# A change to a kernel

A Trainium2 kernel in Tile for eight cores. Each change is traced through the code before it is run; then its result is given, and at the end why.

## The inputs

From the reference program:

~~~python
kernel_name = 'mk_flamingo_gated_d2_seqx_r2_693188'
~~~

The reference program's inputs, by name, type and shape, before any split over the cores:

~~~text
x: bfloat16 [2, 2048, 512]
ctx_768: bfloat16 [2, 128, 384]
g_xattn: bfloat16 [2]
g_ffn: bfloat16 [2]
L0_xattn_Wq: bfloat16 [512, 512]
L0_xattn_bq: bfloat16 [512]
L0_xattn_Wkv: bfloat16 [1024, 384]
L0_xattn_bkv: bfloat16 [1024]
L0_xattn_Wo: bfloat16 [512, 512]
L0_xattn_bo: bfloat16 [512]
L0_ffn_w_router: bfloat16 [512]
L0_ffn_W_qkv: bfloat16 [1536, 512]
L0_ffn_W_out: bfloat16 [512, 512]
L0_ffn_g1: bfloat16 [512]
L0_ffn_g2: bfloat16 [512]
L0_ffn_W1: bfloat16 [1365, 512]
L0_ffn_W2: bfloat16 [1365, 512]
L0_ffn_W3: bfloat16 [512, 1365]
L1_xattn_Wq: bfloat16 [512, 1024]
L1_xattn_Wk: bfloat16 [384, 1024]
L1_xattn_Wv: bfloat16 [384, 1024]
L1_xattn_Wo: bfloat16 [1024, 512]
L1_xattn_bo: bfloat16 [512]
L1_ffn_w1: bfloat16 [2048, 512]
L1_ffn_conv_w: bfloat16 [2048, 1, 3]
L1_ffn_conv_b: bfloat16 [2048]
L1_ffn_w2: bfloat16 [512, 2048]
~~~

## The kernel

This version passes the check below. Parts that the changes do not touch are left out, as marked.

~~~python
import numpy as np
import ml_dtypes
import concourse.bass as bass
from concourse import mybir
from concourse.libnrt import PhysicalAddress
from concourse.masks import make_identity
from concourse.replica_groups import get_dma_mask_from_physical, logical_to_physical_core_id
F32, BF, I16 = mybir.dt.float32, mybir.dt.bfloat16, mybir.dt.int16
ALU = mybir.AluOpType
ACT = mybir.ActivationFunctionType
AX = mybir.AxisListType
GROUP = [list(range(8))]
TINY = 1.2e-38
NEG = -1.0e30
ALL8 = ("core_a", "core_b", "hbm")
def input_shard_spec():
    return {
        "x": ("core_a", ("core_b", "hbm"), None),
        "ctx_768": ("core_a", None, None),
        "L0_ffn_W_qkv": (ALL8, None),
        "L0_ffn_W_out": (ALL8, None),
        "L1_ffn_w1": (ALL8, None),
        "L1_ffn_w2": (None, ALL8),
    }
# ... lines 25 to 45 left out
def _causal_table():
    t = np.zeros((8, 128, 256), np.float32)
    for c in range(8):
        q = 64 * (c % 4) + np.arange(128) % 64
        t[c] = np.where(np.arange(256)[None, :] <= q[:, None], 0.0, NEG)
    return t.reshape(8 * 128, 256).astype(ml_dtypes.bfloat16)
def _const_table():
    ind0 = np.zeros((128, 4, 128), np.float32)
    ind1 = np.zeros((128, 8, 128), np.float32)
    for j in range(4):
        for e in range(4):
            ind0[32 * j + e, e] = -1.0
    for j in range(2):
        for e in range(8):
            ind1[64 * j + e, e] = -1.0
    return np.concatenate([ind0.reshape(128, -1), ind1.reshape(128, -1)], 1).astype(ml_dtypes.bfloat16)
def kernel(tc, ins, outs):
    nc = tc.nc
    ins = {k: v[:] for k, v in ins.items()}
    V, S, G, PE = nc.vector, nc.scalar, nc.gpsimd, nc.tensor
# ... lines 66 to 70 left out
    if True:
# ... lines 72 to 77 left out
        def pb(shape, dt=F32):
            return psB.tile(shape, dt, name="pb", tag="B")
        def pvv(shape, dt=F32):
            return psV.tile(shape, dt, name="pv", tag="V")
        def pt_(shape, dt=F32):
            return psT.tile(shape, dt, name="pt", tag="T")
        turn = [0]
        def pm_(shape, dt=F32):
            turn[0] = (turn[0] + 1) % 6
            return (pb, pvv, pb, pvv, pb, pt_)[turn[0]](shape, dt)
        def pc(shape, dt=F32):
            return psC.tile(shape, dt, name="pc", tag="C")
        flip = [0]
        def evac(o, i):
            flip[0] ^= 1
            if flip[0]:
                V.tensor_copy(o, i)
            else:
                S.copy(o, i)
    cst_d = nc.inline_tensor(_const_table(), name="cst_tab")
    tab_d = nc.inline_tensor(_core_table(), name="core_tab")
    cau_d = nc.inline_tensor(_causal_table(), name="causal_tab")
    def body(fast):
        x_sb = wk.tile([128, 4, 512], BF, name="x_sb", tag="xs")
        nc.sync.dma_start(out=x_sb[:], in_=ins["x"][0].rearrange("(t p) d -> p t d", p=128))
        ctx_sb = cp.tile([128, 384], BF, name="ctx_sb")
        nc.scalar.dma_start(out=ctx_sb[:], in_=ins["ctx_768"][0])
        l0n = wk.tile([128, 7168], BF, name="l0n", tag="A")
# ... lines 106 to 110 left out
        cst = cp.tile([128, 1536], BF, name="cst")
        ind0 = cst[:, 0:512].rearrange("p (e c) -> p e c", e=4)
        ind1 = cst[:, 512:1536].rearrange("p (e c) -> p e c", e=8)
        tab = cp.tile([128, 72], F32, name="tab")
        nc.sync.dma_start(out=tab[:], in_=tab_d[bass.ds(pid * 128, 128), :])
        cau = cp.tile([128, 256], BF, name="cau")
        vec = cp.tile([32, 128], BF, name="vec")
# ... lines 118 to 123 left out
        bv_row = wk.tile([1, 512], BF, name="bv_row", tag="hs")
        nc.scalar.dma_start(out=bv_row[:].rearrange("o (t j d) -> o t j d", t=4, j=4), in_=bkv_v[1].unsqueeze(0))
        bo0 = wk.tile([1, 512], BF, name="bo0", tag="rr")
        bo1 = cp.tile([1, 512], BF, name="bo1")
        cwn = cp.tile([16, 384], BF, name="cwn")
        gsb = cp.tile([128, 4], BF, name="gsb")
        wr_bc = cp.tile([128, 512], BF, name="wr_bc")
        w12n = wk.tile([128, 2, 1024], BF, name="w12n", tag="x1b")
        w1n = w12n[:, 0, :].rearrange("p (a d) -> p a d", a=2)
        w2n = w12n[:, 1, :].rearrange("p (a d) -> p a d", a=4)
        n2 = wk.tile([128, 2304], BF, name="n2", tag="att", bufs=2)
# ... lines 135 to 137 left out
        n1 = wk.tile([128, 2048], BF, name="n1", tag="att", bufs=2)
# ... lines 139 to 147 left out
        wk1 = wk.tile([128, 3, 1024], BF, name="wk1", tag="kvA")
        nc.sync.dma_start(out=wk1[:], in_=ins["L1_xattn_Wk"].rearrange("(t p) e -> p t e", p=128))
        wv1 = wk.tile([128, 3, 1024], BF, name="wv1", tag="kvB")
# ... lines 151 to 153 left out
        wqo1 = wk.tile([128, 8192], BF, name="wqo1", tag="E")
# ... lines 155 to 160 left out
        idb = cp.tile([128, 128], BF, name="idb")
        make_identity(nc, idb[:])
        idf = cp.tile([128, 128], F32, name="idf")
        make_identity(nc, idf[:])
        ones = cp.tile([128, 128], BF, name="ones")
        V.memset(ones[:], 1.0)
        onesf = cp.tile([128, 128], F32, name="onesf")
        V.memset(onesf[:], 1.0)
        tri = cp.tile([128, 128], F32, name="tri")
# ... lines 170 to 172 left out
        iot = cp.tile([128, 256], BF, name="iot")
# ... lines 174 to 180 left out
        mxp = cp.tile([128, 4, 128], BF, name="mxp")
        V.memset(mxp[:], 0.0)
        mxp1 = mxp
        mhalf = cp.tile([128, 4], F32, name="mhalf")
        V.memset(mhalf[:], -0.5)
        def rsq(out_ap, in_ap):
            G.tensor_tensor(out_ap, in_ap, mhalf[0:in_ap.shape[0], 0:in_ap.shape[1]], ALU.pow)
        def rstd_of(var_ap, shape, eps, name):
            w = wk.tile([shape[0], 2, shape[1]], F32, name=name + "r")
            G.tensor_scalar(w[:, 0, :], var_ap, eps, None, ALU.add)
            rsq(w[:, 1, :], w[:, 0, :])
            return w[:, 1, :]
        def stats(xt, P, n, name):
            st = wk.tile([P, n, 6], F32, name=name + "st")
            mv = wk.tile([P, n, 2], F32, name=name + "mv")
            for t in range(n):
                V.bn_stats(st[:, t, :], xt[:, t, :])
                V.bn_aggr(mv[:, t, :], st[:, t, :])
            return mv
        def to_T(src, n, name, ev=evac):
            dst = wk.tile([128, 4, n * 128], BF, name=name, tag="uT")
            for t in range(n):
                p = pm_([128, 4, 128], BF)
                for d in range(4):
                    PE.transpose(p[:, d, :], src[:, t, d * 128:(d + 1) * 128], idb[:])
                ev(dst[:, :, t * 128:(t + 1) * 128], p[:])
            return dst
        l0t = wk.tile([128, 7168], BF, name="l0t", tag="C")
        def wT(src, nrow, ncol, dst):
            for r in range(0, nrow, 2):
                nn = min(2, nrow - r)
                p = pm_([128, ncol, nn * 128], BF)
                for i in range(nn):
                    for c in range(ncol):
                        PE.transpose(p[:, c, i * 128:(i + 1) * 128], src[:, r + i, c * 128:(c + 1) * 128], idb[:])
                evac(dst[:, :, r * 128:(r + nn) * 128], p[:])
            return dst
# ... lines 218 to 221 left out
        u0 = wk.tile([128, 4, 512], BF, name="u0", tag="ub")
# ... lines 223 to 227 left out
        cT = cp.tile([128, 3, 128], BF, name="cT")
# ... lines 229 to 240 left out
        tg = cp.tile([128, 4], F32, name="tg")
# ... lines 242 to 245 left out
        vt = cp.tile([128, 32], F32, name="vt")
# ... lines 247 to 251 left out
        cwT = cp.tile([128, 3, 16], F32, name="cwT")
        V.tensor_copy(cwT[:], cwT_ps[:])
        sc0 = float(1.0 / np.sqrt(32.0))
        kT0 = wk.tile([128, 16, 128], BF, name="kT0", tag="ub")
# ... lines 256 to 261 left out
        v0 = wk.tile([128, 16, 33], BF, name="v0", tag="v0")
# ... lines 263 to 269 left out
        qT0 = [wk.tile([128, 512], BF, name="qT0", tag="qo", bufs=8) for _ in range(4)]
# ... lines 271 to 275 left out
        def exchange(o, i, how, pat, stream=None):
            with tc.collective(replica_groups=GROUP, shared_outs=[o], sems=1, stream=stream) as cc:
                inc = cc.remote_dma_broadcast_einops(o, i, remote_sem=cc.sems[0], **{how: pat})
                cc.wait_inc(cc.sems[0], inc, acquire=[o])
        wqo = wk.tile([128, 8192], BF, name="wqo", tag="B")
        wqkvT = wqo[:, 0:6144].rearrange("p (t c) -> p t c", t=4)
        woutT = wqo[:, 6144:8192].rearrange("p (t c) -> p t c", t=4)
        fw2T = wk.tile([128, 4, 1456], BF, name="fw2T", tag="D")
        fw3T = wk.tile([91, 16, 512], BF, name="fw3T", tag="A")
        fw1T = wk.tile([128, 4, 1456], BF, name="fw1T", tag="C")
        shr = wk.tile([128, 768 + 256 + 728 * 2 + 1024], BF, name="shr", tag="m4b")
# ... lines 287 to 319 left out
        def send_weights(grp):
            with tc.collective(replica_groups=GROUP, shared_outs=[g[0] for g in grp], sems=len(grp), stream="w" if fast else None) as cc:
                incs = [cc.remote_dma_broadcast_einops(o, i, remote_sem=cc.sems[k], repeat=pat) for k, (o, i, pat) in enumerate(grp)]
                for k, g in enumerate(grp):
                    cc.wait_inc(cc.sems[k], incs[k], acquire=[g[0]])
        send_weights(groups[0])
        if fast:
            send_weights(groups[1])
        nwsum = wk.tile([128, 1], F32, name="nwsum")
        V.reduce_sum(nwsum[:], wr_bc[:], AX.X)
        V.tensor_scalar(nwsum[:], nwsum[:], -1.0, None, ALU.mult)
        wsum = wk.tile([128, 2], F32, name="wsum")
        V.tensor_reduce(wsum[:, 0:1], w1n, AX.XY, ALU.add, apply_absolute_value=True)
        V.tensor_reduce(wsum[:, 1:2], w2n, AX.XY, ALU.add, apply_absolute_value=True)
        wsa = wk.tile([128, 8, 2], F32, name="wsa")
        exchange(wsa[:], wsum[:], "repeat", "R p f -> S p R f", stream="q" if fast else None)
        early.close()
        rcs = cp.tile([128, 2, 64], F32, name="rcs")
        def attention(qT, kT, v, dh, ind, mxt, name):
            oT = []
            nj, ne = 128 // dh, 16 * dh // 128
            if not fast:
                maxT = wk.tile([128, 512], BF, name=name + "maxT", tag="maxT")
                pm = pt_([128, 512], BF)
                for t in range(4):
# ... lines 345 to 354 left out
                    PE.transpose(pm[:, t * 128:(t + 1) * 128], mxt[:, t, :], idb[:])
                    yield oT
                S.copy(maxT[:], pm[:, :])
            gc = 4 * dh // 128
            def scores(g):
                att = wk.tile([128, 4, 512], BF, name=name + "att", tag="att", bufs=2)
                for i in range(4):
# ... lines 362 to 364 left out
                    if dh == 32:
                        PE.matmul(p[:, :], lhsT=kT[:, e * 4 + j, :], rhs=qT[e][:, :], start=True, stop=fast)
                    else:
                        PE.matmul(p[:, :], lhsT=kT[js, e, :], rhs=qT[e][js, :], start=True, stop=fast)
                    if not fast:
                        PE.matmul(p[:, :], lhsT=ind[js, e, :], rhs=maxT[js, :], start=False, stop=True)
                    S.activation(att[:, i, :], p[:, :], ACT.Exp)
                return att
            def values(g, att, ts):
                ons = []
                for t in ts:
                    po = pvv([128, 4, dh + 1])
                    for i in range(4):
                        PE.matmul(po[:, i, :], lhsT=att[:, i, t * 128:(t + 1) * 128], rhs=v[:, g * 4 + i, :], start=True, stop=True)
                    rc = rcs[:, dh // 64, g * 16 + t * 4:g * 16 + t * 4 + 4].unsqueeze(2)
                    V.reciprocal(rc, po[:, :, dh:dh + 1])
                    on = wk.tile([128, 4, dh], BF, name=name + "on", tag="on", bufs=8)
                    V.tensor_tensor(on[:], po[:, :, 0:dh], rc.to_broadcast([128, 4, dh]), ALU.mult)
                    ons.append(on[:].rearrange("p h d -> p (h d)"))
                return ons
            def turned(ons):
                pt = pt_([128, gc, 512], BF)
                for t in range(4):
                    for c in range(gc):
                        PE.transpose(pt[:, c, t * 128:(t + 1) * 128], ons[t][:, c * 128:(c + 1) * 128], idb[:])
                o = wk.tile([128, gc, 512], BF, name=name + "oT", tag="oT", bufs=4)
                (evac if dh == 32 else S.copy)(o[:], pt[:])
                oT.extend(o[:, c, :] for c in range(gc))
            a = {}
            order = "s0 v0a s1 v0b s2 v1a t0 v1b s3 v2a" if dh == 32 else "s0 v0a s1 v0b v1a t0 v1b s2 s3 v2a"
            for step in (order + " v2b t1 t2 v3a v3b t3").split():
# ... lines 396 to 402 left out
                else:
                    a[g, "o"] += values(g, a.pop(g), (2, 3))
                yield oT
        for oT0 in attention(qT0, kT0, v0, 32, ind0, mxp, "a0"):
            pass
        x1 = cp.tile([128, 4, 512], F32, name="x1")
        for t in range(4):
            p = pm_([128, 512])
            for e in range(4):
                PE.matmul(p[:, :], lhsT=oT0[e][:, t * 128:(t + 1) * 128], rhs=wo0T[:, e, :], start=e == 0, stop=False)
            PE.matmul(p[:, :], lhsT=ones[0:1, :], rhs=bo0[:], start=False, stop=True)
            V.scalar_tensor_tensor(x1[:, t, :], p[:, :], tx0, x_sb[:, t, :], ALU.mult, ALU.add)
        x1b = wk.tile([128, 4, 512], BF, name="x1b", tag="kvA")
        S.copy(x1b[:], x1[:])
        sc1 = 0.125
        kT1 = cp.tile([128, 8, 128], BF, name="kT1")
        for ee in range(2):
            p = pm_([128, 4, 128])
            for i in range(4):
                e = ee * 4 + i
                for c in range(3):
                    PE.matmul(p[:, i, :], lhsT=wk1[:, c, e * 128:(e + 1) * 128], rhs=cT[:, c, :], start=c == 0, stop=c == 2)
            S.copy(kT1[:, ee * 4:ee * 4 + 4, :], p[:])
        v1 = cp.tile([128, 16, 65], BF, name="v1")
        V.memset(v1[:, :, 64:65], 1.0)
        for k in range(2):
            p = pm_([128, 512])
            for c in range(3):
                PE.matmul(p[:, :], lhsT=cT[:, c, :], rhs=wv1[:, c, k * 512:(k + 1) * 512], start=c == 0, stop=c == 2)
            S.copy(v1[:, k * 8:k * 8 + 8, 0:64], p[:, :].rearrange("p (h d) -> p h d", h=8))
        if not fast:
            send_weights(groups[1])
        mv1 = stats(x1, 128, 4, "ln1")
        r1 = rstd_of(mv1[:, :, 1], [128, 4], 1e-5, "ln1e")
        sown = cp.tile([128, 4], F32, name="sown")
        x2 = x1
        for t in range(4):
            jk = wk.tile([128, 512], F32, name="jk", tag="f512", bufs=3)
            V.tensor_tensor_reduce(jk[:], x1[:, t, :], wr_bc[:], 1.0, 0.0, ALU.mult, ALU.add, sown[:, t:t + 1])
        V.scalar_tensor_tensor(sown[:], mv1[:, :, 0], nwsum[:], sown[:], ALU.mult, ALU.add)
        V.tensor_tensor(sown[:], sown[:], r1, ALU.mult)
        sall = cp.tile([128, 8, 4], F32, name="sall")
        exchange(sall[:], sown[:], "repeat", "R p f -> S p R f")
        l2 = wk.tile([128, 6, 4], F32, name="l2")
        gr, kk, kv2, s2, nm, nb = (l2[:, i, :] for i in range(6))
        V.tensor_scalar(gr, r1, tf0, None, ALU.mult)
        V.tensor_scalar(kk, gr, 1.0, None, ALU.add)
        V.tensor_tensor(kv2, mv1[:, :, 1], kk, ALU.mult)
        V.tensor_tensor(kv2, kv2, kk, ALU.mult)
        G.tensor_scalar(kv2, kv2, 1e-5, None, ALU.add)
        rsq(s2, kv2)
        V.scalar_tensor_tensor(nb, mv1[:, :, 0], -1.0, gr, ALU.mult, ALU.mult)
        V.tensor_tensor(s2, s2, kk, ALU.mult)
        V.scalar_tensor_tensor(nm, mv1[:, :, 0], -1.0, s2, ALU.mult, ALU.mult)
        u2 = wk.tile([128, 4, 512], BF, name="u2", tag="ub")
        qT1 = [wk.tile([128, 512], BF, name="qT1", tag="qo", bufs=8) for _ in range(8)]
        sel = wk.tile([128, 4], F32, name="sel")
        def dense():
            u2T = wk.tile([128, 4, 512], BF, name="u2T", tag="uT")
            for t in range(4):
                S.activation(u2[:, t, :], x1[:, t, :], ACT.Identity, scale=s2[:, t:t + 1], bias=nm[:, t:t + 1])
                p = pb([128, 4, 128], BF)
                for d in range(4):
                    PE.transpose(p[:, d, :], u2[:, t, d * 128:(d + 1) * 128], idb[:])
                S.copy(u2T[:, :, t * 128:(t + 1) * 128], p[:])
                yield
            for e in range(8):
                p = pb([128, 512])
                for d in range(4):
                    PE.matmul(p[:, :], lhsT=wq1[:, d, e * 128:(e + 1) * 128], rhs=u2T[:, d, :], start=d == 0, stop=d == 3)
                S.mul(qT1[e][:], p[:, :], sc1)
                yield
            for k, oT1 in enumerate(attention(qT1, kT1, v1, 64, ind1, mxp1, "a1")):
                if k == 8:
                    for t in range(4):
                        G.tensor_scalar(x2[:, t, :], x1[:, t, :], kk[:, t:t + 1], nb[:, t:t + 1], ALU.mult, ALU.add)
                yield
            cf = wk.tile([128, 4], F32, name="cf")
            V.tensor_scalar(cf[:], sel[:], -1.0, 1.0, ALU.mult, ALU.add)
            V.tensor_scalar(cf[:], cf[:], tx1, None, ALU.mult)
            for t in range(4):
                p = pb([128, 512])
                for e in range(8):
                    PE.matmul(p[:, :], lhsT=oT1[e][:, t * 128:(t + 1) * 128], rhs=wo1[:, e, :], start=e == 0, stop=False)
                PE.matmul(p[:, :], lhsT=ones[0:1, :], rhs=bo1[:], start=False, stop=True)
                yield
                V.scalar_tensor_tensor(x2[:, t, :], p[:, :], cf[:, t:t + 1], x2[:, t, :], ALU.mult, ALU.add)
            yield
        dn = dense()
        def keep(n, pool=pt_):
            p = pool([128, 512])
            for _ in range(n):
                PE.matmul(p[:, :], lhsT=idb[:], rhs=cst[:, 0:512], start=True, stop=True)
        def fill(n):
            if fast:
                for _ in range(n):
                    next(dn, None)
        ms = contextlib.ExitStack()
        ms.enter_context(tc.manual_schedule(engines={mybir.EngineType.PE}))
        msd = contextlib.ExitStack()
        msd.enter_context(tc.manual_schedule(engines={mybir.EngineType.DVE}))
        if not fast:
            for _ in dn:
                pass
        sb_ps = pc([128, 512])
        for t in range(4):
            PE.transpose(sb_ps[:, t * 128:(t + 1) * 128], sown[:, t:t + 1].to_broadcast([128, 128]), idf[:])
        s_bc = wk.tile([128, 512], F32, name="s_bc", tag="sbc")
        V.tensor_copy(s_bc[:], sb_ps[:, :])
        rk = pc([128, 4])
        zr = wk.tile([1, 4], BF, name="zr")
        V.memset(zr[:], 0.0)
        PE.matmul(rk[:, :], lhsT=ones[0:1, :], rhs=zr[:], start=True, stop=False)
        def count(M):
            for i in range(4):
                PE.matmul(rk[:, i:i + 1], lhsT=M[:, i * 128:(i + 1) * 128], rhs=ones[:, 0:1], start=False, stop=False)
        nM = [0]
        def newM():
            nM[0] += 1
            if nM[0] % 2 or not fast:
                return wk.tile([128, 512], BF, name="M", tag="M", bufs=3)
            return wk.tile([128, 512], BF, name="M", tag="oT", bufs=4)
        for t in range(4):
            M = newM()
            if t > 0:
                V.tensor_scalar(M[:, 0:t * 128], s_bc[:, 0:t * 128], sown[:, t:t + 1], 0.0, ALU.subtract, ALU.is_lt)
            V.scalar_tensor_tensor(M[:, t * 128:(t + 1) * 128], s_bc[:, t * 128:(t + 1) * 128], sown[:, t:t + 1],
                                   tri[:], ALU.subtract, ALU.is_lt)
            if t < 3:
                V.tensor_scalar(M[:, (t + 1) * 128:], s_bc[:, (t + 1) * 128:], sown[:, t:t + 1], TINY, ALU.subtract, ALU.is_lt)
            count(M)
            fill(1)
            keep(1)
        sj = wk.tile([128, 16], F32, name="sj")
        V.tensor_copy(sj[:].rearrange("p (r t) -> p r t", r=4), sall[:, bass.ds(b4, 4), :])
        V.tensor_tensor(sj[:], sj[:], tab[:, 18:34], ALU.mult)
        V.tensor_tensor(sj[:], sj[:], tab[:, 34:50], ALU.add)
        for k in range(16):
            if k == 0:
                keep(2)
            if k in (1, 3, 5, 7, 9):
                fill(1)
            M = newM()
            V.tensor_scalar(M[:], s_bc[:], sj[:, k:k + 1], tab[:, 2 + k:3 + k], ALU.subtract, ALU.is_lt)
            count(M)
        PE.matmul(rk[:, :], lhsT=ones[0:1, :], rhs=zr[:], start=False, stop=True)
        P = wk.tile([128, 4, 256], BF, name="P", tag="P")
        for t in range(4):
            V.tensor_scalar(P[:, t, :], iot[:], rk[:, t:t + 1], None, ALU.is_equal)
        V.tensor_scalar(sel[:], rk[:, :], 256.0, None, ALU.is_lt)
        snd = wk.tile([128, 8, 4, 64], BF, name="snd", tag="kvB")
        for dd in range(2):
            p = pc([128, 2, 256])
            for i in range(2):
                d = dd * 2 + i
                for t in range(4):
                    PE.matmul(p[:, i, :], lhsT=x1b[:, t, d * 128:(d + 1) * 128], rhs=P[:, t, :], start=t == 0, stop=t == 3)
            pv = p[:].rearrange("p i (g s) -> p g i s", g=4)
            V.tensor_scalar(snd[:, 0:4, dd * 2:dd * 2 + 2, :], pv, tab[:, 0:1], None, ALU.mult)
            S.activation(snd[:, 4:8, dd * 2:dd * 2 + 2, :], pv, ACT.Copy, scale=tab[:, 1:2])
        rcv = wk.tile([128, 8, 4, 64], BF, name="rcv", tag="m4b")
        exchange(rcv[:].rearrange("p r d s -> p r (d s)"), snd[:].rearrange("p r d s -> p r (d s)"), "rearrange", "R p S f -> S p R f")
        ws2 = wk.tile([128, 2], F32, name="ws2")
        V.reduce_sum(ws2[:], wsa[:].rearrange("p r f -> p f r"), AX.X)
        p = pc([128, 2])
        PE.matmul(p[:, :], lhsT=onesf[:], rhs=ws2[:], start=True, stop=True)
        sw = cp.tile([128, 2], F32, name="sw")
        V.tensor_scalar(sw[:], p[:, :], 1.0 / (2048 * 512), 1e-5, ALU.mult, ALU.max)
        hsw = wk.tile([128, 2, 2], F32, name="hsw")
        V.tensor_scalar(hsw[:, 0, :], sw[:], 0.5, None, ALU.mult)
        V.tensor_scalar(hsw[:, 1, :], sw[:], -0.5, None, ALU.mult)
        wqs = [wk.tile([128, 1024], BF, name="wqb0", tag="f512", bufs=3), wk.tile([128, 1024], BF, name="wqb1", tag="sbc")]
        for k in range(2):
            a = wk.tile([128, 1024], BF, name="wqa", tag="f512", bufs=3)
            V.tensor_scalar(a[:], w12n[:, k, :], hsw[:, 1, k:k + 1], None, ALU.is_lt)
            if k == 0:
                V.scalar_tensor_tensor(wqs[k][:], w12n[:, k, :], hsw[:, 0, k:k + 1], a[:], ALU.is_gt, ALU.subtract)
        fill(3)
        rsm2 = wk.tile([128, 3, 256], BF, name="rsm2", tag="hb")
        rv = rcv[:, bass.ds(b4, 4), :, :].rearrange("p r d s -> p r (d s)")
        V.tensor_tensor(rsm2[:, 0:2, :], rv[:, 0:2, :], rv[:, 2:4, :], ALU.add)
        V.tensor_tensor(rsm2[:, 2, :], rsm2[:, 0, :], rsm2[:, 1, :], ALU.add)
        px = pc([64, 512], BF)
        for d in range(4):
            PE.transpose(px[:, d * 128:(d + 1) * 128], rsm2[:, 2, d * 64:(d + 1) * 64], idb[:])
        fill(1)
        x1s = wk.tile([64, 1, 512], F32, name="x1s")
        mvs = stats(px[:, :].unsqueeze(1), 64, 1, "lns")
        S.copy(x1s[:, 0, :], px[:, :])
        rs2w = wk.tile([64, 4], F32, name="rs2w")
        G.tensor_scalar(rs2w[:, 0:1], mvs[:, 0, 1:2], 1.0 + 1e-6, 1e-11, ALU.mult, ALU.add)
        G.tensor_scalar(rs2w[:, 1:2], mvs[:, 0, 1:2], 1e-5, None, ALU.add)
        rsq(rs2w[:, 2:4], rs2w[:, 0:2])
        V.scalar_tensor_tensor(wqs[1][:], w12n[:, 1, :], hsw[:, 0, 1:2], a[:], ALU.is_gt, ALU.subtract)
        s_w1 = wk.tile([128, 4, 256], BF, name="s_w1")
        p = pb([128, 4, 256], BF)
        for d in range(4):
            for a in range(2):
                PE.transpose(p[:, d, a * 128:(a + 1) * 128], wqs[0][:, a * 512 + d * 128:a * 512 + (d + 1) * 128], idb[:])
        S.copy(s_w1[:], p[:])
        s_w2 = wk.tile([128, 2, 512], BF, name="s_w2")
        p = pb([128, 2, 512], BF)
        for c in range(2):
            for d in range(4):
                PE.transpose(p[:, c, d * 128:(d + 1) * 128], wqs[1][:, d * 256 + c * 128:d * 256 + (c + 1) * 128], idb[:])
        S.copy(s_w2[:], p[:])
        hs1 = wk.tile([64, 512], BF, name="hs1", tag="hs")
        V.tensor_scalar(hs1[:], px[:, :], mvs[:, 0, 0:1], rs2w[:, 2:3], ALU.subtract, ALU.mult)
        us = wk.tile([64, 512], F32, name="us")
        def ms_of(src, name):
            st = wk.tile([64, 6], F32, name=name + "st")
            mv = wk.tile([64, 2], F32, name=name + "mv")
            V.bn_stats(st[:], src)
            V.bn_aggr(mv[:], st[:])
            m2 = wk.tile([64, 1], F32, name=name + "m2")
            V.scalar_tensor_tensor(m2[:], mv[:, 0:1], mv[:, 0:1], mv[:, 1:2], ALU.mult, ALU.add)
            return rstd_of(m2[:], [64, 1], 1e-6, name + "e")
        def small_T(src, name, gT=None):
            p = pc([128, 4, 64], BF)
            for d in range(4):
                PE.transpose(p[:, d, :], src[:, d * 128:(d + 1) * 128], idb[0:64, 0:64])
            dst = wk.tile([128, 4, 64], BF, name=name)
            if gT is None:
                V.tensor_copy(dst[:], p[:])
            else:
                V.tensor_tensor(dst[:], p[:], gT.unsqueeze(2).to_broadcast([128, 4, 64]), ALU.mult)
            return dst
        hT = small_T(hs1, "hT", g1T)
        keep(1)
        hall = wk.tile([128, 8, 256], BF, name="hall", tag="kvB")
        exchange(hall[:], hT[:].rearrange("p d s -> p (d s)"), "repeat", "R p f -> S p R f")
        qTm = wk.tile([128, 4, 64], BF, name="qTm")
        p = pc([128, 4, 64])
        for e in range(4):
            for d in range(4):
                PE.matmul(p[:, e, :], lhsT=wqkvT[:, d, e * 128:(e + 1) * 128], rhs=hT[:, d, :], start=d == 0, stop=d == 3)
        V.tensor_scalar(qTm[:], p[:], sc0, None, ALU.mult)
        fill(2)
        hb = wk.tile([128, 4, 4, 64], BF, name="hb", tag="hb")
        V.tensor_copy(hb[:].rearrange("p d r s -> p r d s"), hall[:, bass.ds(b4, 4), :].rearrange("p r (d s) -> p r d s", d=4))
        fill(1)
        hbv = hb[:].rearrange("p d r s -> p d (r s)")
        kvm = wk.tile([128, 2, 1024], BF, name="kvm", tag="xs")
        kTm = kvm[:, 0, :].rearrange("p (e k) -> p e k", e=4)
        vm = kvm[:, 1, :].rearrange("p (k e) -> p k e", k=2)
        mm = wk.tile([128, 8], F32, name="mm")
        pm = wk.tile([128, 8, 256], BF, name="pm", tag="kvB")
        ssum = wk.tile([128, 8], F32, name="ssum")
        def k_proj(ee):
            p = pc([128, 2, 256])
            for i in range(2):
                e = ee * 2 + i
                for d in range(4):
                    PE.matmul(p[:, i, :], lhsT=wqkvT[:, d, 512 + e * 128:512 + (e + 1) * 128], rhs=hbv[:, d, :], start=d == 0, stop=d == 3)
            (S.copy if ee else V.tensor_copy)(kTm[:, ee * 2:ee * 2 + 2, :], p[:])
        def v_proj(k):
            p = pc([128, 512])
            for d in range(4):
                PE.matmul(p[:, :], lhsT=hbv[:, d, k * 128:(k + 1) * 128], rhs=wqkvT[:, d, 1024:1536], start=d == 0, stop=d == 3)
            V.tensor_copy(vm[:, k, :], p[:, :])
        def softmax(j):
            p = (pvv if j == 3 else pb)([128, 2, 256])
            PE.matmul(p[:, :, :], lhsT=idb[:], rhs=cau[:].unsqueeze(1).to_broadcast([128, 2, 256]), start=True, stop=False)
            for e in range(4):
                hh, pr = e % 2, e // 2
                js = slice(j * 32, (j + 1) * 32)
                PE.matmul(p[64 * hh:64 * hh + 64, pr, :], lhsT=qTm[js, e, :], rhs=kTm[js, e, :], start=False, stop=e >= 2)
            V.reduce_max(mm[:, j * 2:j * 2 + 2], p[:], AX.X, negate=True)
            for i in range(2):
                ii = j * 2 + i
                S.activation(pm[:, ii, :], p[:, i, :], ACT.Exp, bias=mm[:, ii:ii + 1], accum_out=ssum[:, ii:ii + 1])
        k_proj(0)
        V.tensor_scalar(us[:], x1s[:, 0, :], mvs[:, 0, 0:1], rs2w[:, 3:4], ALU.subtract, ALU.mult)
        k_proj(1)
        softmax(0)
        softmax(1)
        v_proj(0)
        softmax(2)
        softmax(3)
        v_proj(1)
        pmT = wk.tile([128, 4, 2, 2, 128], BF, name="pmT", tag="m4b")
        po = pc([128, 2, 4, 32])
        def turn_p(j):
            p = (pt_, pc, pb, pc)[j]([128, 2, 2, 128], BF)
            for i in range(2):
                for k in range(2):
                    PE.transpose(p[:, i, k, :], pm[:, j * 2 + i, k * 128:(k + 1) * 128], idb[:])
            (S.copy if j > 1 else V.tensor_copy)(pmT[:, j], p[:])
        def times_v(j):
            for pr in range(2):
                for hh in range(2):
                    h = (2 * pr + hh) * 4 + j
                    for k in range(2):
                        PE.matmul(po[64 * hh:64 * hh + 64, pr, j, :], lhsT=pmT[:, j, pr, k, 64 * hh:64 * hh + 64],
                                  rhs=vm[:, k, h * 32:(h + 1) * 32], start=k == 0, stop=k == 1)
# ... lines 698 to 708 left out
        rsum = wk.tile([128, 8], F32, name="rsum")
        V.reciprocal(rsum[:], ssum[:])
        on = wk.tile([128, 2, 4, 32], BF, name="mon", tag="x1b")
# ... lines 712 to 716 left out
        oT = wk.tile([128, 4, 64], BF, name="moT_s", tag="v0")
# ... lines 718 to 722 left out
        rr = wk.tile([64, 512], F32, name="rr", tag="rr")
        V.tensor_tensor(rr[:], xa[:, :], us[:], ALU.add)
        rr2 = ms_of(rr[:], "rm2")
        PT = cp.tile([64, 4, 512], BF, name="PT")
        def turn_P(g):
            Pp = pvv([64, 2, 512], BF)
            for t in range(4):
                for i in range(2):
                    PE.transpose(Pp[:, i, t * 128:(t + 1) * 128], P[:, t, (g + i) * 64:(g + i + 1) * 64], idb[:])
            S.copy(PT[:, g:g + 2, :], Pp[:])
        fill(3)
        turn_P(0)
        keep(1)
        hs2 = wk.tile([64, 512], BF, name="hs2", tag="hs")
        V.tensor_scalar(hs2[:], rr[:], rr2, None, ALU.mult)
        h2T = small_T(hs2, "h2T", g2T)
        keep(1)
        x2s = x1s
        dl = us
        V.scalar_tensor_tensor(x2s[:, 0, :], rr[:], tg[0:64, 2:3], x1s[:, 0, :], ALU.mult, ALU.add)
        V.tensor_tensor(dl[:], rr[:], us[:], ALU.subtract)
        V.tensor_scalar(dl[:], dl[:], tg[0:64, 2:3], None, ALU.mult)
        gT = wk.tile([91, 16, 64], BF, name="gT", tag="sbc")
        for hf in range(2):
# ... lines 747 to 754 left out
            th = wk.tile([91, 8, 64], F32, name="th", tag="f512", bufs=3)
            S.activation(th[:], p1[:], ACT.Tanh, scale=0.5)
            sl = wk.tile([91, 8, 64], F32, name="sl", tag="f512", bufs=3)
# ... lines 758 to 767 left out
        w1qT = wk.tile([128, 4, 2048], BF, name="w1qT", tag="B")
        w2qT = wk.tile([128, 16, 512], BF, name="w2qT", tag="C")
        with tc.collective(replica_groups=GROUP, shared_outs=[w1qT[:], w2qT[:]], sems=2, stream="q" if fast else None) as cc:
            i1 = cc.remote_dma_broadcast_einops(w1qT[:], s_w1[:], remote_sem=cc.sems[0], repeat="R p t c -> S p t (R c)")
            i2 = cc.remote_dma_broadcast_einops(w2qT[:], s_w2[:], remote_sem=cc.sems[1], repeat="R p k d -> S p (R k) d")
            cc.wait_inc(cc.sems[0], i1, acquire=[w1qT[:]])
            cc.wait_inc(cc.sems[1], i2, acquire=[w2qT[:]])
        mvs2 = stats(x2s, 64, 1, "lns2")
        rs2 = rstd_of(mvs2[:, :, 1], [64, 1], 1e-5, "lns2e")
        fill(1)
        turn_P(2)
        fill(1)
        u2s = wk.tile([64, 512], BF, name="u2s", tag="hs")
        V.tensor_scalar(u2s[:], x2s[:, 0, :], mvs2[:, 0, 0:1], rs2, ALU.subtract, ALU.mult)
        u2sT = small_T(u2s, "u2sT")
        fill(1)
        p = pc([128, 8, 64])
        for e in range(8):
            for d in range(4):
                PE.matmul(p[:, e, :], lhsT=wq1[:, d, e * 128:(e + 1) * 128], rhs=u2sT[:, d, :], start=d == 0, stop=d == 3)
        qTs = wk.tile([128, 8, 64], BF, name="qTs", tag="kT0")
        V.tensor_scalar(qTs[:], p[:], sc1, None, ALU.mult)
        V.scalar_tensor_tensor(dl[:], xf[:, :], tg[0:64, 2:3], dl[:], ALU.mult, ALU.add)
        keep(1, pvv)
        mms = wk.tile([128, 8], F32, name="mms")
        sms = wk.tile([128, 8, 128], F32, name="sms", tag="m4b")
        pms = wk.tile([128, 8, 128], BF, name="pms", tag="hb")
        for j in range(2):
            p = pc([128, 4, 128])
            for e in range(8):
                hh, pr = e % 2, e // 2
                js = slice(j * 64, (j + 1) * 64)
                PE.matmul(p[64 * hh:64 * hh + 64, pr, :], lhsT=qTs[js, e, :], rhs=kT1[js, e, :], start=True, stop=True)
            jr = slice(j * 4, j * 4 + 4)
            V.reduce_max(mms[:, jr], p[:], AX.X)
            V.tensor_tensor(sms[:, jr, :], p[:], mms[:, jr].unsqueeze(2).to_broadcast([128, 4, 128]), ALU.subtract)
            S.activation(pms[:, jr, :], sms[:, jr, :], ACT.Exp)
        fill(1)
        keep(3)
        pmsT = wk.tile([128, 2, 4, 128], BF, name="pmsT", tag="P")
        son = wk.tile([128, 4, 2, 64], BF, name="son", tag="x1b")
        rss = wk.tile([128, 2, 4, 1], F32, name="rss")
        for j in range(2):
            p = (pvv if j else pc)([128, 4, 128], BF)
            for i in range(4):
                PE.transpose(p[:, i, :], pms[:, j * 4 + i, :], idb[:])
            V.tensor_copy(pmsT[:, j], p[:])
            keep(1)
        for j in range(2):
            po = (pb if j else pc)([128, 4, 65])
            for pr in range(4):
                for hh in range(2):
                    PE.matmul(po[64 * hh:64 * hh + 64, pr, :], lhsT=pmsT[:, j, pr, 64 * hh:64 * hh + 64],
                              rhs=v1[:, (2 * pr + hh) * 2 + j, :], start=True, stop=True)
            V.reciprocal(rss[:, j], po[:, :, 64:65])
            V.tensor_tensor(son[:, :, j, :], po[:, :, 0:64], rss[:, j].to_broadcast([128, 4, 64]), ALU.mult)
        fill(1)
        pt = pc([128, 4, 128], BF)
        for pr in range(4):
            PE.transpose(pt[:, pr, :], son[:, pr].rearrange("p j d -> p (j d)"), idb[:])
        soT = wk.tile([128, 8, 64], BF, name="soT", tag="v0")
        V.tensor_copy(soT[:], pt[:].rearrange("p r (h q) -> p (r h) q", h=2))
        keep(1, pvv)
        ys = pc([64, 512])
        for e in range(8):
            PE.matmul(ys[:, :], lhsT=soT[:, e, :], rhs=wo1[:, e, :], start=e == 0, stop=False)
        PE.matmul(ys[:, :], lhsT=ones[0:1, 0:64], rhs=bo1[:], start=False, stop=True)
        dlb = wk.tile([64, 512], BF, name="dlb", tag="hs")
        V.scalar_tensor_tensor(dlb[:], ys[:, :], tg[0:64, 1:2], dl[:], ALU.mult, ALU.add)
        fill(1)
        keep(4)
        dall = wk.tile([64, 8, 512], BF, name="dall", tag="kvA")
        exchange(dall[:], dlb[:], "repeat", "R p f -> S p R f")
        db = wk.tile([64, 4, 512], BF, name="db", tag="x1b")
        V.tensor_copy(db[:], dall[:, bass.ds(b4, 4), :])
        mv3 = wk.tile([128, 4, 2], F32, name="mv3")
        xq = wk.tile([128, 4, 512], BF, name="xq", tag="ub")
        x3 = x2
        xqT = wk.tile([128, 4, 512], BF, name="xqT", tag="uT")
        hsb = wk.tile([128, 16, 514], BF, name="hsb", tag="A")
        r3 = wk.tile([128, 3, 4], F32, name="r3")
        st3 = wk.tile([128, 4, 6], F32, name="st3")
        am = wk.tile([128, 4, 2], F32, name="am")
        xcs, xis = [None] * 4, [None] * 4
        scp = [None] * 4
        def sc_mm(t):
            scp[t] = pvv([128, 512])
            for g in range(4):
                PE.matmul(scp[t][:, :], lhsT=PT[:, g, t * 128:(t + 1) * 128], rhs=db[:, g, :], start=g == 0, stop=g == 3)
        def sc_add(t):
            V.tensor_tensor(x3[:, t, :], scp[t][:, :], x2[:, t, :], ALU.add)
        def rstd3(t):
            V.bn_stats(st3[:, t, :], x3[:, t, :])
            V.bn_aggr(mv3[:, t, :], st3[:, t, :])
            tt = slice(t, t + 1)
            G.tensor_scalar(r3[:, 0, tt], mv3[:, t, 1:2], 1e-5, None, ALU.add)
            rsq(r3[:, 1, tt], r3[:, 0, tt])
        def norm3(i):
            V.scalar_tensor_tensor(r3[:, 2, i:i + 1], mv3[:, i, 0:1], -1.0, r3[:, 1, i:i + 1], ALU.mult, ALU.mult)
            xcs[i] = wk.tile([128, 512], F32, name="xc", tag="f512", bufs=3)
            S.activation(xcs[i][:], x3[:, i, :], ACT.Identity, scale=r3[:, 1, i:i + 1], bias=r3[:, 2, i:i + 1])
        def amax(t):
            V.tensor_reduce(am[:, t, 0:1], xcs[t][:], AX.X, ALU.max, apply_absolute_value=True)
            V.tensor_scalar(am[:, t, 1:2], am[:, t, 0:1], 1e-5, 1.0 / 127.0, ALU.max, ALU.mult)
            V.reciprocal(am[:, t, 0:1], am[:, t, 1:2])
        def to_int(t):
            xis[t] = wk.tile([128, 512], I16, name="xi", tag="M", bufs=3)
            V.tensor_scalar(xis[t][:], xcs[t][:], am[:, t, 0:1], None, ALU.mult)
        def to_q(t):
            V.tensor_scalar(xq[:, t, :], xis[t][:], am[:, t, 1:2], None, ALU.mult)
        def turn_q(t):
            p = pc([128, 4, 128], BF)
            for d in range(4):
                PE.transpose(p[:, d, :], xq[:, t, d * 128:(d + 1) * 128], idb[:])
            (V.tensor_copy if t >= 2 else S.copy)(xqT[:, :, t * 128:(t + 1) * 128], p[:])
        def ffn_in(h, c, act=False):
            hc = slice(h * 256, h * 256 + 256)
            p = pm_([128, 2, 256])
            for i in range(2):
                for d in range(4):
                    PE.matmul(p[:, i, :], lhsT=w1qT[:, d, (c + i) * 128:(c + i + 1) * 128], rhs=xqT[:, d, hc], start=d == 0, stop=d == 3)
            o = hsb[:, c:c + 2, 1 + h * 256:257 + h * 256]
            if act or h or c % 4:
                S.mul(o, p[:], sw[:, 0:1])
            else:
                V.tensor_scalar(o, p[:], sw[:, 0:1], None, ALU.mult)
        oga = wk.tile([128, 8, 512], BF, name="oga", tag="kvA")
        with tc.manual_schedule(engines={mybir.EngineType.Activation}):
            dm = wk.tile([1, 1], F32, name="dm")
            S.activation(dm[:], db[0:1, 0, 0:1], ACT.Silu)
            sc_mm(0)
            fill(1)
            sc_add(0)
            rstd3(0)
            sc_mm(1)
            fill(1)
            sc_add(1)
            norm3(0)
            rstd3(1)
            sc_mm(2)
# ... lines 908 to 939 left out
        hsd = wk.tile([128, 9], BF, name="hsd")
        V.tensor_copy(hsd[:, 0:8:2], xqT[:, :, 0])
        V.tensor_copy(hsd[:, 1:8:2], xqT[:, :, 511])
        xh = wk.tile([128, 4, 3], BF, name="xh")
        V.tensor_copy(xh[:, :, 1], xqT[:, :, 256])
        msd.close()
        okr = wk.tile([128, 2, 128], F32, name="okr")
# ... lines 947 to 949 left out
        okc = wk.tile([128, 2], F32, name="okc")
        V.reduce_sum(okc[:, 0:1], okr[:, 1, :], AX.X)
        V.tensor_scalar(hsd[:, 8:9], okc[:, 0:1], -1.0, 128.0, ALU.mult, ALU.add)
        hal = wk.tile([128, 8, 9], BF, name="hal")
        exchange(hal[:], hsd[:], "repeat", "R p f -> S p R f")
        hv = hal[:, :, 0:8].rearrange("p r (d e) -> p d e r", e=2)
        for side, col in ((0, 50), (1, 58)):
            hm = wk.tile([128, 4, 8], F32, name="hm", tag="hm", bufs=2)
            V.tensor_tensor(hm[:], hv[:, :, 1 - side, :], tab[:, col:col + 8].unsqueeze(1).to_broadcast([128, 4, 8]), ALU.mult)
            hr = wk.tile([128, 4], F32, name="hr", tag="hr", bufs=2)
            V.reduce_sum(hr[:], hm[:], AX.X)
            V.tensor_copy(xh[:, :, 2 * side], hr[:])
        dg = wk.tile([128, 16, 3, 128], BF, name="dg", tag="D")
# ... lines 963 to 975 left out
        ffn_in(1, 4)
        bad = None
        if fast:
            V.reduce_sum(okc[:, 1:2], hal[:, :, 8], AX.X)
            pbad = pc([128, 1])
            PE.matmul(pbad[:, :], lhsT=onesf[:], rhs=okc[:, 1:2], start=True, stop=True)
            bad = cp.tile([1, 1], mybir.dt.int32, name="bad")
            V.tensor_copy(bad[:], pbad[0:1, :])
        ssb = wk.tile([128, 16, 512], BF, name="ssb", tag="E")
        q2 = ssb
        al = wk.tile([128, 4], F32, name="al")
        mx = [[wk.tile([128, 2, 256], BF, name="mxa", tag="oT", bufs=4) for _ in range(2)] for _ in range(2)]
# ... lines 988 to 1005 left out
        def merge(h):
            mxa, mna = mx[h]
            V.scalar_tensor_tensor(mxa[:], mna[:], -1.0, mxa[:], ALU.mult, ALU.max)
            V.tensor_tensor(mxa[:, 0, :], mxa[:, 0, :], mxa[:, 1, :], ALU.max)
        def scales(h):
            mxa = mx[h][0]
            p = pc([128, 2, 128], BF)
            for t in range(2):
                PE.transpose(p[:, t, :], mxa[:, 0, t * 128:(t + 1) * 128], idb[:])
            a2 = wk.tile([128, 3, 2], F32, name="a2", tag="a2", bufs=2)
            V.reduce_max(a2[:, 0, :], p[:], AX.X)
            V.tensor_scalar(a2[:, 1, :], a2[:, 0, :], 1e-5, 1.0 / 127.0, ALU.max, ALU.mult)
            V.reciprocal(a2[:, 2, :], a2[:, 1, :])
            V.tensor_scalar(al[:, h * 2:h * 2 + 2], a2[:, 1, :], sw[:, 1:2], tf1, ALU.mult, ALU.mult)
            return a2
        def quant(h, a2):
# ... lines 1022 to 1025 left out
            scb = wk.tile([128, 256], F32, name="scb", tag="scb", bufs=2)
            V.tensor_copy(scb[:], p[:, :])
            late, prev = [], None
            for c in range(0, 16, 2):
                qi = wk.tile([128, 2, 256], I16, name="qi", tag="qo", bufs=8)
# ... lines 1031 to 1034 left out
                elif h and (pool or c in (6, 12)):
                    S.copy(q2[:, c:c + 2, hc], qi[:])
                else:
                    if prev:
# ... lines 1039 to 1046 left out
        ogb = wk.tile([128, 2, 8, 512], BF, name="ogb", tag="B")
# ... lines 1048 to 1058 left out
        for o, qi in late:
            S.copy(o, qi[:])
        outb = wk.tile([128, 4, 512], BF, name="outb", tag="xs")
        orow = out.rearrange("b (r t p) d -> t p (b r) d", r=4, t=4, p=128)
        ogc = wk.tile([128, 8, 512], BF, name="ogc", tag="A")
        pw = [None] * 4
        def mm(t, c0=0, c1=16, cols=slice(0, 512)):
            if c0 == 0:
                pw[t] = pm_([128, 512])
            late_last1 = (0, 1, 4, 5, 2, 3, 10, 11, 6, 7, 8, 9, 12, 13, 14, 15)
            late_last = (0, 1, 4, 5, 8, 9, 2, 3, 6, 7, 10, 11, 12, 13, 14, 15)
            for k in range(c0, c1):
                c = (late_last if t < 2 else late_last1)[k]
                PE.matmul(pw[t][:, cols], lhsT=q2[:, c, t * 128:(t + 1) * 128], rhs=w2qT[:, c, cols], start=k == 0, stop=k == 15)
            if c1 == 16:
                V.scalar_tensor_tensor(outb[:, t, cols], pw[t][:, cols], al[:, t:t + 1], x3[:, t, cols], ALU.mult, ALU.add)
        ccs = [None]
        stores = []
        if fast:
            tail = contextlib.ExitStack()
        def send(t, cols=slice(0, 512), k=0, new=True):
            og = oga[:] if t == 0 else ogc[:] if t == 3 else ogb[:, t - 1]
            if not fast:
                if cols.stop == 512:
                    exchange(og, outb[:, t, :], "repeat", "R p f -> S p R f")
                    nc.sync.dma_start(out=orow[t], in_=og)
                return
            buf = oga[:] if t == 0 else ogc[:] if t == 3 else ogb[:]
            if new:
                tail.close()
                ccs[0] = tail.enter_context(tc.collective(replica_groups=GROUP, shared_outs=[buf], sems=2, stream="o%d" % t))
            cc = ccs[0]
            sem = cc.sems[k]
            for arm in tc.SwitchCoreId([mybir.EngineType.Pool], n=128):
                r = arm.logical % 8
                me = arm.pa.phys
                dst = logical_to_physical_core_id(arm.logical - r)
                pa = PhysicalAddress.from_phys(dst)
                if r:
                    cc.remote_dma(og[:, r, cols], outb[:, t, cols], remote_sem=sem, pid=pa.pnc,
                                  routing_id=pa.rid, dma_engine_mask=get_dma_mask_from_physical(me, dst))
                else:
                    if new:
                        cc.wait_entry_barrier(synchronizes=[buf])
                    n = sum(bin(get_dma_mask_from_physical(logical_to_physical_core_id(arm.logical + i), dst)).count("1")
                            for i in range(1, 8))
                    cc.wait_inc(sem, n, acquire=[og[:, :, cols]])
        def store_all():
            for arm in tc.SwitchCoreId([mybir.EngineType.SP], n=128):
                if arm.logical % 8:
                    continue
                stores = []
                def store(o, i):
                    one = nc.sync.dma_start(out=o, in_=i)
                    for old in stores:
                        tc.declare_no_dep(one.ins, old.ins, reason="output rows of other tokens")
                    stores.append(one)
                lo, hi = slice(0, 256), slice(256, 512)
                own = out[0, 0:512].rearrange("(t p) d -> p t d", p=128)
                store(orow[0][:, 1:8], oga[:, 1:8])
                store(own[:, 0:2], outb[:, 0:2])
                store(orow[1][:, 1:8], ogb[:, 0, 1:8])
                store(orow[2][:, 1:8], ogb[:, 1, 1:8])
                store(own[:, 2:4], outb[:, 2:4])
                store(orow[3][:, 1:8, lo], ogc[:, 1:8, lo])
                store(orow[3][:, 1:8, hi], ogc[:, 1:8, hi])
        mm(0, 0, 15)
        mm(1, 0, 2)
        a21 = scales(1)
        mm(0, 15, 16)
        mm(1, 2, 4)
        msd.close()
        ms.close()
        send(0)
        with tc.manual_schedule(engines={mybir.EngineType.PE}):
            quant(1, a21)
            mm(1, 4, 16)
        send(1)
        mm(2)
        send(2, k=1, new=False)
        lo, hi = slice(0, 256), slice(256, 512)
        mm(3, cols=lo)
        send(3, lo)
        pw[0] = pm_([128, 512])
        for c in range(16):
            PE.matmul(pw[0][:, hi], lhsT=q2[:, c, 384:512], rhs=w2qT[:, c, hi], start=c == 0, stop=c == 15)
        V.scalar_tensor_tensor(outb[:, 3, hi], pw[0][:, hi], al[:, 3:4], x3[:, 3, hi], ALU.mult, ALU.add)
        send(3, hi, k=1, new=False)
        if fast:
            store_all()
            tail.close()
        return bad
    bad = body(True)
    with tc.If(nc.values_load(bad[0:1, 0:1], min_val=0, max_val=1 << 20) > 0):
        body(False)
    es.close()
~~~

## The check

Each version is built for the chip and then run in the instruction-level simulator with its race detector on. The run must end, and the outputs must be finite and agree with the reference within bounds. A version can fail by a data race, a semaphore race, a deadlock, NaN or inf, wrong values, a read of memory that it has not written, or a refusal by the build. The simulator fills memory that was never written with NaN and refuses most reads of bytes that still belong to an earlier tile. Tile gives a tile its slot at its first write; tiles of one tag take their slots in the order in which the code first writes them, while other ready work may be reordered; a deadlock over slots is found when the kernel is built.

## Change 1, to the kernel above

~~~diff
--- before.py
+++ after.py
@@ -477,6 +477,8 @@
                     for t in range(4):
                         G.tensor_scalar(x2[:, t, :], x1[:, t, :], kk[:, t:t + 1], nb[:, t:t + 1], ALU.mult, ALU.add)
                 yield
+            if not fast:
+                yield "out"
             cf = wk.tile([128, 4], F32, name="cf")
             V.tensor_scalar(cf[:], sel[:], -1.0, 1.0, ALU.mult, ALU.add)
             V.tensor_scalar(cf[:], cf[:], tx1, None, ALU.mult)
@@ -502,8 +504,9 @@
         msd = contextlib.ExitStack()
         msd.enter_context(tc.manual_schedule(engines={mybir.EngineType.DVE}))
         if not fast:
-            for _ in dn:
-                pass
+            for part in dn:
+                if part == "out":
+                    break
         sb_ps = pc([128, 512])
         for t in range(4):
             PE.transpose(sb_ps[:, t * 128:(t + 1) * 128], sown[:, t:t + 1].to_broadcast([128, 128]), idf[:])
@@ -588,7 +591,6 @@
         fill(1)
         x1s = wk.tile([64, 1, 512], F32, name="x1s")
         mvs = stats(px[:, :].unsqueeze(1), 64, 1, "lns")
-        S.copy(x1s[:, 0, :], px[:, :])
         rs2w = wk.tile([64, 4], F32, name="rs2w")
         G.tensor_scalar(rs2w[:, 0:1], mvs[:, 0, 1:2], 1.0 + 1e-6, 1e-11, ALU.mult, ALU.add)
         G.tensor_scalar(rs2w[:, 1:2], mvs[:, 0, 1:2], 1e-5, None, ALU.add)
@@ -608,6 +610,7 @@
         S.copy(s_w2[:], p[:])
         hs1 = wk.tile([64, 512], BF, name="hs1", tag="hs")
         V.tensor_scalar(hs1[:], px[:, :], mvs[:, 0, 0:1], rs2w[:, 2:3], ALU.subtract, ALU.mult)
+        S.copy(x1s[:, 0, :], px[:, :])
         us = wk.tile([64, 512], F32, name="us")
         def ms_of(src, name):
             st = wk.tile([64, 6], F32, name=name + "st")
@@ -835,6 +838,9 @@
         dlb = wk.tile([64, 512], BF, name="dlb", tag="hs")
         V.scalar_tensor_tensor(dlb[:], ys[:, :], tg[0:64, 1:2], dl[:], ALU.mult, ALU.add)
         fill(1)
+        if not fast:
+            for _ in dn:
+                pass
         keep(4)
         dall = wk.tile([64, 8, 512], BF, name="dall", tag="kvA")
         exchange(dall[:], dlb[:], "repeat", "R p f -> S p R f")
~~~

### Trace

**1. The hunks.**
- Hunk 1, in `dense()`: `if not fast: yield "out"`, ahead of `cf`. It adds no instruction.
- Hunk 2: in `body(False)`, `dn` stops at `"out"` instead of being drained. It touches `cf`, `sel`, `x2`, `oT1` and PSUM tag B by position.
- Hunk 3: `S.copy(x1s[:, 0, :], px[:, :])` leaves its place after `stats`.
- Hunk 4: the same copy returns after `hs1`. It touches `px` (tag C) and `x1s`.
- Hunk 5: in `body(False)`, the rest of `dn` is drained after `dlb` and before `keep(4)`.

**2. Generator control.** Does the `break` lose the rest of `dense`? The loop yields `None` for four transposes, eight projections and each attention step, then `"out"`. A `break` does not close a generator that `dn` still names. The second loop resumes at `cf`. It yields once per `t` after the bias matmul, runs each `scalar_tensor_tensor`, yields once more and ends. In slow mode `fill` has `if fast:`, so nothing resumes it between. In fast mode the new yield is skipped, so the number of pieces per `fill(1)` is unchanged.

**3. `sel` and `cf`.** Who writes `sel` before `cf` reads it? The writer is `V.tensor_scalar(sel[:], rk[:, :], 256.0, None, ALU.is_lt)`. The old slow order traced `cf` ahead of it; the new one traces `cf` after `dlb`, far behind it. This moves a read behind its write. In fast mode the position depends on `fill`, whose counts are untouched.

**4. Lifetime of `oT1` in slow mode.** `gc = 4*64//128 = 2`, so groups 0 to 3 make four tiles `[128, 2, 512]`, filling tag `oT` with `bufs=4`. They now live until `dlb`. Does anyone first write tag `oT` in between? `newM` has `if nM[0] % 2 or not fast`, so every slow M takes tag `M`: call 1, call 2 and call 20 alike. The next `oT` tiles are `mxa`, after the exchange of `dall`. No slot wait closes into a cycle.

**5. Other operands of the late projection.** `wo1` is also read by the `ys` matmuls just before, and `bo1` by their bias row, so both are live. Tag E is taken next by `ssb`, later. `ones` and `kk` are not rebound in the printed lines. `x2` was formed at `k == 8` during attention, before `"out"`. The late `scalar_tensor_tensor` updates `x2[:, t, :]`, and `sc_add` reads it afterwards, so the order holds.

**6. PSUM tag B under fixed PE and DVE order.** PE then runs: `ys`, four groups of nine matmuls into `pb`, `keep(4)`. DVE runs: `dlb`, two `cf` operations, four updates. Could tile t wait on something behind it? For t=0 the last earlier tag B user is the `po` of j=1, freed by its `reciprocal` and product into `son`, both ahead of `dlb`. For t=1 and t=3 an earlier slot is freed by update t-1 or older, which waits only on matmuls already issued. Even one slot would drain.

**7. The moved copy: data.** Does anything read `x1s` between its old and new places? `rs2w`, `wqs[1]`, `s_w1`, `s_w2` and `hs1` read `mvs`, weights or `px`. The first reader of `x1s` is `V.tensor_scalar(us[:], x1s[:, 0, :], ...)`, after `k_proj(0)`, and the next is `x2s`. Both lie after the copy in the code, so they take a dependency on it.

**8. The moved copy: PSUM.** VectorE and ScalarE both read `px`. The Trainium skill's PSUM page counts read against read in one bank and quadrant as a collision. The framework orders same-bank accesses of two engines within a tensor, so the copy now waits for `hs1` instead of `hs1` waiting for the copy. ScalarE reading PSUM into fp32 SBUF is legal and the shapes `[64, 512]` are unchanged.

**9. Cycle through that wait.** `hs1` needs `px`, `mvs` and `rs2w`; the last comes from GpSimd, which needs `mvs`. None needs `x1s`. DVE holds `wqs[1]` before `hs1`; that needs `a` and weights. ScalarE's `s_w1` and `s_w2` copies need PE only, and ScalarE is not yet under manual order. The next tag C tile is in `small_T(hs1, ...)`, whose transposes already need `hs1`; with `px` released by the copy, they wait at most for one ScalarE instruction that depends on earlier work.

**10. Weighing.** The riskiest new access is the later ScalarE read of `px`, closed by tracked order against `hs1` and by `us` being the first reader of `x1s`. The slow body's late projection is closed by the `not fast` branch of `newM`. Parts of `attention` are left out, but the change does not rest on them. No fault remains, so the forecast is that the check passes.

Verdict before the run: it passes the check (chance of passing: 92 in 100).

### Result

The version passed the check.

## Why change 1 passed

A near version read memory that it had not written, or went out of bounds:

~~~text
concourse.bass_interp.WorkerFailure: Worker process crashed during simulation: 1 (exit code 1), 2 (exit code 1), 3 (exit code 1), 4 (exit code 1), 5 (exit code 1), 6 (exit code 1), 7 (exit code 1), 8 (exit code 1)
Worker 1 raised RuntimeError: Attempt to read data for sbuf tensor sel_4376 (id: 374) accessed memory that's potentially conflicting with
- sel_801 (line 459, id: 105)
(The other workers' errors are in this exception's `raised`, and on stderr.)
~~~

From that version to this one:

~~~diff
--- before.py
+++ after.py
@@ -478,4 +478,6 @@
                         G.tensor_scalar(x2[:, t, :], x1[:, t, :], kk[:, t:t + 1], nb[:, t:t + 1], ALU.mult, ALU.add)
                 yield
+            if not fast:
+                yield "out"
             cf = wk.tile([128, 4], F32, name="cf")
             V.tensor_scalar(cf[:], sel[:], -1.0, 1.0, ALU.mult, ALU.add)
@@ -503,6 +505,7 @@
         msd.enter_context(tc.manual_schedule(engines={mybir.EngineType.DVE}))
         if not fast:
-            for _ in dn:
-                pass
+            for part in dn:
+                if part == "out":
+                    break
         sb_ps = pc([128, 512])
         for t in range(4):
@@ -836,4 +839,7 @@
         V.scalar_tensor_tensor(dlb[:], ys[:, :], tg[0:64, 1:2], dl[:], ALU.mult, ALU.add)
         fill(1)
+        if not fast:
+            for _ in dn:
+                pass
         keep(4)
         dall = wk.tile([64, 8, 512], BF, name="dall", tag="kvA")
@@ -1150,5 +1156,5 @@
         return bad
     bad = body(True)
-    with tc.If(nc.values_load(bad[0:1, 0:1], min_val=0, max_val=1 << 20) >= 0):
+    with tc.If(nc.values_load(bad[0:1, 0:1], min_val=0, max_val=1 << 20) > 0):
         body(False)
     es.close()
~~~

The weak place is `sel` in `body(False)`. It is written by `V.tensor_scalar(sel[:], rk[:, :], 256.0, None, ALU.is_lt)` and read by `V.tensor_scalar(cf[:], sel[:], -1.0, 1.0, ...)` inside `dense()`. Now `yield "out"` and the `break` stop the first loop ahead of `cf`, and the second loop resumes after `dlb`, behind the write.

The near version drained `dn` completely before `sb_ps`, and its `>= 0` made the slow body run even with `bad` zero. Its `cf` therefore read `sel` before any write. The message fits: `sel_4376` touched bytes of `sel_801`, likely the `sel` of the slow and fast bodies respectively. The deciding rule, from the check's description and the message, is that most reads of bytes still belonging to an earlier tile are refused, this read of `sel` among them.

The starting kernel has the same early drain; its `> 0` guard protected it, likely by skipping the slow body. This version restores that guard as well, so its pass probably does not exercise the reordered slow path; this version with `>= 0` is not run.

The moved `S.copy(x1s[:, 0, :], px[:, :])` holds because the first reader, `us`, still follows it.

On a chip. No chip run of this version is shown, and a pass in the simulator leaves that open.

The trace in hindsight. The forecast was right. Step 3 names the weak place, though the pass probably did not run it: `cf` reads `sel`, and the change moves that read behind the write. Recounted: 4 + 16 = 20 calls of `newM`, four `oT` tiles from groups 0 to 3, and eight matmuls plus one bias row make nine per `t`. Step 3 stopped short of saying that the old order read unwritten bytes, and no step weighed the `> 0` guard, which hid this in the starting kernel. Steps 4 and 5 lean on partly left-out attention lines and on the unprinted binding of `wo1`; step 6 does not need the unprinted buffer count. The pass settles the moved copy in the body that ran. The build, which finds a deadlock over slots, covered both bodies; the reads and values of the reordered slow body probably remain not run.

To carry over. When a generator's remaining pieces are drained early on a fallback path, check that every tile they read is already written at that point, and check whether the guard lets the test run that path at all.
